# Selective state-space scan, pairwise message passing and routed expert layers

A Trainium2 kernel in raw Bass, and a series of changes to it. Each change is traced through the code, then its result is given.

Five engine programs run side by side in one block, ordered against each other by counted semaphores that instructions raise. The scan runs in two groups of four batch items. GpSimd's `front` splits `bcf` into the `parts` pieces and computes half of the small-argument polynomial. Then, for each state, the Tensor engine broadcasts rows into PSUM, Scalar forms `dA` and copies `Csb`, Vector forms `dBu` and scans, GpSimd multiplies by `Csb`, and the Tensor engine adds the products up in banks 4 to 7. A routed expert pass follows, then a message-passing phase over eight batch items with `NP` = 8 steps each, whose step semaphores come in pairs by step parity and whose counts come from `cnt`, and then a second expert pass.

## The inputs

The reference program's inputs, by name, type and shape:

~~~text
L0_attn_a_x: float32 [8, 256, 128]
L0_attn_a_Win: float32 [128, 512]
L0_attn_a_bin: float32 [512]
L0_attn_a_Wx: float32 [256, 40]
L0_attn_a_bx: float32 [40]
L0_attn_a_Wdt: float32 [8, 256]
L0_attn_a_bdt: float32 [256]
L0_attn_a_A_log: float32 [256, 16]
L0_attn_a_Dp: float32 [256]
L0_attn_a_Wout: float32 [256, 128]
L0_attn_a_bout: float32 [128]
L0_attn_b_ternary_factor_u: float32 [1024, 128]
L0_attn_b_ternary_factor_v: float32 [1024, 128]
L0_ffn_Wp1: float32 [128, 128]
L0_ffn_bp1: float32 [128]
L0_ffn_Wp2: float32 [128, 8]
L0_ffn_bp2: float32 [8]
L0_ffn_W1: float32 [8, 128, 256]
L0_ffn_b1: float32 [8, 256]
L0_ffn_W2: float32 [8, 256, 128]
L0_ffn_b2: float32 [8, 128]
L0_ffn_Wo: float32 [128, 128]
L0_ffn_bo: float32 [128]
~~~

## The kernel

This version passes the check below. Parts that the changes do not touch are left out, as marked.

~~~python
from contextlib import ExitStack
import concourse.bass as bass
from concourse import mybir
F32 = mybir.dt.float32
BF16 = mybir.dt.bfloat16
F32R = mybir.dt.float32r
U32 = mybir.dt.uint32
U8 = mybir.dt.uint8
ALU = mybir.AluOpType
ACT = mybir.ActivationFunctionType
AX = mybir.AxisListType.X
P = 128
E_CONST = 2.718281828459045
LOG1P_SPLIT = 2.0 ** -7
def wait(eng, sem, value):
    if not isinstance(value, int) or value > 0:
        eng.wait_ge(sem, value)
class Chain:
    def __init__(self, eng, sem, base):
        self.eng, self.sem, self.count = eng, sem, base
    def __call__(self, instruction):
        self.count = self.count + 1
        instruction.then_inc(self.sem, 1)
        self.eng.wait_ge(self.sem, self.count)
def build(nc, x_in, Win, bin_, Wx, bx, Wdt, bdt, A_log, Dp, Wout, bout, Uf, Vf,
          Wp1, bp1, Wp2, bp2, W1, b1, W2, b2, Wo, bo, out):
    B, S, D = x_in.shape
    DI, NS = A_log.shape
    RK = Wdt.shape[0]
    KD = DI // P
    HB = B // 2
    HT = HB * S
    NBK = HT // 512
    CR = Uf.shape[0]
    NP = CR // P
    R = 64
    E, _, FH = W1.shape
    SB = S // P
    SCALE = 0.03125
    NIN = 2 * DI // P
    NBC = 2 * NS
    PARTS = 3 * NBC
    ROWS = NIN + 2 * KD + 4
    CB_BIN, CB_DT, CB_DP = 0, NIN, NIN + KD
    CB_BOUT, CB_BO, CB_BP1, CB_BX = ROWS - 4, ROWS - 3, ROWS - 2, ROWS - 1
    assert D == P and S == 256 and NP == 8 and KD == 2 and E == 8 and FH == 2 * P and NBK == 2
    RT_STEPS = 10
    with ExitStack() as ctx:
        def sb(name, shape, dt=F32):
            return ctx.enter_context(nc.sbuf_tensor(name, shape, dt))
        def sem(name):
            return ctx.enter_context(nc.semaphore(name))
        ps = ctx.enter_context(nc.psum_tensor("ps", [P, 8 * 512], F32))
        def bank(i, n=512, at=0):
            return ps[:, 512 * i + at:512 * i + at + n]
# ... lines 56 to 97 left out
        with ExitStack() as scan_ctx:
            def early(name, shape, dt=F32):
                return scan_ctx.enter_context(nc.sbuf_tensor(name, shape, dt))
# ... lines 101 to 179 left out
        RT_A, RT_AT = 0, 2
        XH_A, XH_AT = 0, 2
        block = ctx.enter_context(nc.Block())
        def runtime(v):
            return not isinstance(v, int)
        def at(v, scale, n):
            return bass.ds(v * scale, n) if runtime(v) else slice(v * scale, v * scale + n)
        def prev_batch(b):
            return bass.ds(b * S - S, S) if runtime(b) else slice((b - 1) * S, b * S)
        snapped = {}
        def prepare(eng, b):
            snapped[eng.engine] = {c: eng.snap(4 * b + c) for c in range(6)} if runtime(b) else None
        def cnt(eng, b, p):
            c = p // 2 + 1
            return snapped[eng.engine][c] if runtime(b) else 4 * b + c
        @block.sync
        def _(sp):
            for g in range(2):
                sp.dma_start(xv[:, g * HB:(g + 1) * HB], x_dram[:, g * HB:(g + 1) * HB]).then_inc(ld_x[g], 16)
                if g == 0:
                    sp.dma_start(win[:], Win).then_inc(ld_mamba, 16)
            wx_v = Wx.rearrange("(k p) n -> p k n", p=P)
            for i in range(3):
                sp.dma_start(wx[:, :, i * NBC:(i + 1) * NBC], wx_v[:, :, RK:]).then_inc(ld_mamba, 16)
            sp.dma_start(wx[:, :, PARTS:], wx_v[:, :, 0:RK]).then_inc(ld_mamba, 16)
            sp.dma_start(wdt[PARTS:PARTS + RK, :], Wdt).then_inc(ld_mamba, 16)
            sp.dma_start(wout[:], Wout.rearrange("(k p) n -> p k n", p=P)).then_inc(ld_late, 16)
            sp.dma_start(wp1[:], Wp1).then_inc(ld_late, 16)
            sp.dma_start(wp2[:], Wp2).then_inc(ld_late, 16)
            sp.dma_start(bp2r[:], bp2.rearrange("(a e) -> a e", a=1)).then_inc(ld_late, 16)
            sp.dma_start(wo[:], Wo).then_inc(ld_late, 16)
            sp.dma_start(uvnat[:, 0], Uf.rearrange("(c p) d -> p c d", p=P)).then_inc(ld_nat, 16)
            sp.dma_start(uvnat[:, 1], Vf.rearrange("(c p) d -> p c d", p=P)).then_inc(ld_nat, 16)
            def load_expert(f, i):
                j = 4 * f + i
                chosen = []
                for s in range(2):
                    wait(sp, rt_idx, (RT_A + 2 if runtime(i) or i >= 2 else RT_A + 1) if f == 0 else RT_AT + 2 * i + s + 1)
                    chosen.append(sp.value_load(idx[0:1, at(2 * i + (f * B + s), 1, 1)], min_val=0, max_val=E - 1))
                for s in range(2):
                    e = chosen[s]
                    wait(sp, f_h, 2 * j - 1 + s)
                    sp.dma_start(w1s[:, s, :], W1[bass.ds(e, 1), :, :].rearrange("a p n -> p (a n)")).then_inc(w1_ld[s], 16)
                    sp.dma_start(b12s[:, at(2 * i + s, 1, 1), :], b12all[:, bass.ds(e, 1), :]).then_inc(w1_ld[s], 16)
                for s in range(2):
                    wait(sp, f_r, 2 * j - 1 + s)
                    sp.dma_start(w2s[:, s, :, :], W2[bass.ds(chosen[s], 1), :, :].rearrange("a (c p) n -> p (a c) n", p=P))\
                        .then_inc(w2_ld[s], 16)
            sp.wait_ge(k_b12c, 1)
            load_expert(0, 0)
            with sp.Fori(1, 4) as i:
                load_expert(0, i)
            load_expert(1, 0)
            with sp.Fori(1, 4) as i:
                load_expert(1, i)
                sp.wait_ge(fin_x, FIN_F2 + i)
                sp.dma_start(out_dram[:, bass.ds(2 * i - 2, 2)], xv[:, bass.ds(2 * i - 2, 2)]).then_inc(st_out, 16)
            sp.wait_ge(fin_x, FIN_F2 + 4)
            sp.dma_start(out_dram[:, B - 2:B], xv[:, B - 2:B]).then_inc(st_out, 16)
            sp.wait_ge(st_out, 16 * 4)
        @block.gpsimd
        def _(pool):
            k = Chain(pool, k_pool, 0)
            k(pool.memset(ident[:], 0.0))
            k(pool.affine_select(out=ident[:], in_=ident[:], compare_op=ALU.not_equal, fill=1.0, base=0,
                                 pattern=[[-1, P]], channel_multiplier=1))
            k(pool.memset(sel32[:], 0.0))
            for i in range(3):
                k(pool.affine_select(out=sel32[:], in_=sel32[:], compare_op=ALU.not_equal, fill=1.0,
                                     base=-NBC * i, pattern=[[-1, NBC]], channel_multiplier=1))
            k(pool.memset(neghalf[:], -0.5))
            k(pool.memset(econst[:], E_CONST))
            k(pool.memset(eps[:], 1e-5))
            k(pool.iota(iota8[:], pattern=[[1, E]], base=E, channel_multiplier=0, allow_small_or_imprecise_dtypes=True))
            def ln_rstd_(c, nb):
                n = SB * nb
                pool.wait_ge(ln_mv, c + 1)
                pool.tensor_tensor(veps[:, 0:n], mv[:, 0:n, 1], eps[:, 0:n], ALU.add).then_inc(ln_eps, 1)
                pool.wait_ge(ln_eps, c + 1)
                pool.tensor_tensor(rstd[:, 0:n], veps[:, 0:n], neghalf[:, 0:n], ALU.pow).then_inc(ln_rstd, 1)
            def rt_exp(r, nb):
                pool.wait_ge(rt_d, r + 1)
                pool.tensor_tensor(rt[:, 2, 0:nb], econst[:, 0:nb * E].rearrange("a (b e) -> a b e", e=E),
                                   rt[:, 1, 0:nb], ALU.pow).then_inc(rt_pow, 1)
# ... lines 264 to 266 left out
            def split_weights():
                pool.wait_ge(ld_nat, 32)
                pool.tensor_copy(uvnat_pair[0][:], uvnat[:]).then_inc(k_nat, 1)
                pool.wait_ge(k_nat, 1)
                pool.tensor_tensor(uvnat_pair[1][:], uvnat[:], uvnat_pair[0][:].bitcast(F32), ALU.subtract)\
                    .then_inc(k_natlow, 1)
            def split_stream(i):
                tok = slice(2 * i * S, (2 * i + 2) * S)
                pool.wait_ge(ln_hT, LN_F1 + i + 1)
                pool.tensor_copy(hT_pair[0][:, tok], hT[:, tok]).then_inc(k_split, 1)
                pool.wait_ge(k_split, i + 1)
                pool.tensor_tensor(hT_pair[1][:, tok], hT[:, tok], hT_pair[0][:, tok].bitcast(F32), ALU.subtract)\
                    .then_inc(k_hTlow, 1)
            def front(g):
                k_ = Chain(pool, m_partspool, 4 * g)
                pool.wait_ge(m_bcf, 2 * g + 2)
                k_(pool.tensor_copy(parts[:], bcf[0:PARTS, :]))
                k_(pool.tensor_tensor(res[:], bcf[0:PARTS, :], parts[:], ALU.subtract))
                k_(pool.tensor_copy(mid[2 * NBC:PARTS, :], res[2 * NBC:PARTS, :]))
                k_(pool.tensor_copy(parts[NBC:2 * NBC, :], res[NBC:2 * NBC, :]))
                pool.tensor_tensor(parts[2 * NBC:PARTS, :], res[2 * NBC:PARTS, :], mid[2 * NBC:PARTS, :], ALU.subtract)\
                    .then_inc(m_parts, 1)
                k_ = Chain(pool, m_polypool, 3 * g)
                pool.wait_ge(m_parts, g + 1)
                pool.wait_ge(m_e, 2 * g + 2)
                k_(pool.tensor_scalar(hC[:, 0], eb[:, 1], 1.0 / 3.0, -0.5, ALU.mult, ALU.add))
                k_(pool.tensor_tensor(hC[:, 1], hC[:, 0], eb[:, 1], ALU.mult))
                k_(pool.tensor_scalar(hC[:, 0], hC[:, 1], 1.0, None, ALU.add))
                pool.tensor_tensor(poly[:, 1], hC[:, 0], eb[:, 1], ALU.mult).then_inc(m_poly, 1)
                pool.wait_ge(m_poly, g + 1)
            def scan_step(J, r):
                for k in range(2):
                    pool.wait_ge(s_scan[r][k], J + 1)
                    if k == 0:
                        pool.wait_ge(s_Csb[r], J + 1)
                    wait(pool, s_sum[1 - r][k], J + r)
                    pool.tensor_tensor(hC[:, k], h[:, k], Csb[:, r], ALU.mult).then_inc(s_hC[r][k], 1)
            for g in range(2):
                J0 = g * NS // 2
                front(g)
                if g == 0:
                    split_weights()
                for r in range(2):
                    scan_step(J0, r)
                with pool.Fori(J0 + 1, J0 + NS // 2) as J:
                    for r in range(2):
                        scan_step(J, r)
                ln_rstd_(LN_A1 + g, HB)
                rt_exp(RT_A + g, HB)
            for i in range(4):
                ln_rstd_(LN_F1 + i, 2)
# ... lines 318 to 320 left out
            def qh_step(b, p):
                for i in range(2):
                    pool.wait_ge(a_tau[p % 2][i], cnt(pool, b, p))
                    wait(pool, a_pv[p % 2], cnt(pool, b, p - 2))
                    pool.sem_inc(pool_passed, 1)
                    pool.tensor_scalar(qh[:, p % 2, i].rearrange("p k s -> p (k s)"), tau[:, i], 0.5, 0.5,
                                       ALU.mult, ALU.add).then_inc(a_qh[p % 2][i], 1)
            def batch(b, first=False, last=False):
                prepare(pool, b)
                for p in range(NP):
                    if not (last and p == NP - 1):
                        qh_step(b, p + 1)
                    if not first and p == 1:
                        ln_rstd_(LN_AT - 1 + b, 1)
                    if not first and p == 5:
                        rt_exp(RT_AT - 1 + b, 1)
            qh_step(0, 0)
            batch(0, first=True)
            with pool.Fori(1, B - 1) as b:
                batch(b)
            batch(B - 1, last=True)
            ln_rstd_(LN_AT + B - 1, 1)
            rt_exp(RT_AT + B - 1, 1)
        @block.scalar
        def _(act):
# ... lines 346 to 358 left out
            act.dma_start(alog[:].rearrange("p (k n) -> p k n", k=KD), A_log.rearrange("(k p) n -> p k n", p=P))\
                .then_inc(ld_scan, 16)
            def ln_copy(c, nb, tok, src):
                act.wait_ge(ln_tp, c + 1)
                act.activation(hT[:, tok], src, ACT.Copy).then_inc(ln_hT, 1)
            def fin_copy(f, nb, src, bias, scale):
                wait(act, fin_xp, f)
                act.activation(gT[:, 0:nb * S], src, ACT.Identity, bias=bias, scale=scale).then_inc(fin_gT, 1)
            def rt_gelu(r, nb, src):
                act.wait_ge(rt_r1, r + 1)
                act.activation(g1[:, 0:nb], src, ACT.Gelu, bias=cols[:, CB_BP1:CB_BP1 + 1]).then_inc(rt_g, 1)
            act.wait_ge(k_rows, 1)
            act.copy(cols[:], bank(7, ROWS)).then_inc(k_cols, 1)
            act.wait_ge(k_b12, 1)
            act.copy(b12all[:].rearrange("p e c -> p c e"), bank(6, 3 * E).rearrange("p (c e) -> p c e", e=E))\
# ... lines 374 to 378 left out
            act.wait_ge(k_cols, 1)
            def scan_step(J, r, j, first=False):
                for k in range(2):
                    if first:
                        act.wait_ge(m_u, 2 * g + k + 1)
                    wait(act, s_scan[1 - r][k], J + r)
                    n = k * NS + r + 2 * j
                    act.activation(dA[:, k, :, 1:], delta[:, k].rearrange("p (b s) -> p b s", s=S)[:, :, 1:],
                                   ACT.Exp, scale=negA[:, at(n, 1, 1)]).then_inc(s_dA[r][k], 1)
                act.wait_ge(s_C[r], J + 1)
                wait(act, s_hC[r][1], J)
                act.copy(Csb[:, r], ps[:, 2 * 512:2 * 512 + HT]).then_inc(s_Csb[r], 1)
            for g in range(2):
                for t in range(2 * NIN):
# ... lines 393 to 409 left out
                for r in range(2):
                    scan_step(J0, r, 0, first=True)
                with act.Fori(1, NS // 2) as j:
                    for r in range(2):
                        scan_step(j + J0, r, j)
                act.wait_ge(fin_g, FIN_A + g + 1)
                fin_copy(FIN_A + g, HB, ps[:, 0:HT], cols[:, CB_BOUT:CB_BOUT + 1], 1.0)
                ln_copy(LN_A1 + g, HB, slice(g * HT, (g + 1) * HT), ps[:, 0:HT])
                rt_gelu(RT_A + g, HB, bank(2, HB))
            for i in range(8):
                low, w, c = i // 4, i // 2 % 2, i % 2
                act.wait_ge(k_uvf, i + 1)
                act.copy(uvfT[low][:, w, c * 512:(c + 1) * 512], bank(4 + i % 4)).then_inc(k_uvfT, 1)
            def ffn_gelu(f, i):
                j = 4 * f + i
                for s in range(2):
                    wait(act, f_r, 2 * j - 1 + s)
                    act.wait_ge(f_h, 2 * j + s + 1)
                    for c in range(2):
                        ins = act.activation(gf[:, s, c], bank(s, S, c * S), ACT.Gelu,
                                             bias=b12s[:, at(2 * i + s, 1, 1), c])
                    ins.then_inc(f_g, 1)
            def ffn_fin(f, fi):
                act.wait_ge(fin_g, fi - (B if f else 0) + 1)
                fin_copy(fi, 2, bank(3), bo3[:, 0:1], 0.3)
            ffn_gelu(0, 0)
            with act.Fori(1, 4) as i:
                ffn_fin(0, FIN_F1 + i - 1)
                ffn_gelu(0, i)
                ln_copy(LN_F1 + i - 1, 2, bass.ds(i * 2 * S - 2 * S, 2 * S), bank(7))
            ffn_fin(0, FIN_F1 + 3)
            def tanh_step(b, p):
                for i in range(2):
                    act.wait_ge(a_f[p % 2], cnt(act, b, p))
                    wait(act, a_qh[(p - 1) % 2][i], cnt(act, b, p - 1))
                    act.activation(tau[:, i], bank(i), ACT.Tanh, scale=0.5).then_inc(a_tau[p % 2][i], 1)
            def uvT_step(b, p):
                act.wait_ge(a_uv[p % 2], cnt(act, b, p))
                wait(act, a_nt[p % 2], cnt(act, b, p - 2))
                act.mul(uvT[:, p % 2], bank(5), SCALE).then_inc(a_uvT[p % 2], 1)
            def nat_step(b, p):
                act.wait_ge(a_nt[p % 2], cnt(act, b, p))
                wait(act, a_pv[p % 2], cnt(act, b, p - 2))
                act.copy(nat[:, p % 2].rearrange("p a c -> p (a c)"), bank(6)).then_inc(a_nat[p % 2], 1)
            def batch(b, first=False, last=False):
                prepare(act, b)
                for p in range(NP):
                    if not first:
                        if p == 3:
                            ln_copy(LN_AT - 1 + b, 1, prev_batch(b), bank(5, S))
                        if p == 4:
                            rt_gelu(RT_AT - 1 + b, 1, bank(5, 1))
                    if not (last and p == NP - 1):
                        tanh_step(b, p + 1)
                        if not (last and p == NP - 2):
                            uvT_step(b, p + 2)
                        nat_step(b, p + 1)
                    if not first and p == 0:
                        act.wait_ge(a_g[1], cnt(act, b, -1))
                        fin_copy(FIN_AT - 1 + b, 1, bank(7, S), 0.0, SCALE)
            uvT_step(0, 0)
            ln_copy(LN_F1 + 3, 2, slice(6 * S, 8 * S), bank(7))
            uvT_step(0, 1)
            tanh_step(0, 0)
            nat_step(0, 0)
            batch(0, first=True)
            with act.Fori(1, B - 1) as b:
                batch(b)
            batch(B - 1, last=True)
            act.wait_ge(a_g[1], cnt(act, B, -1))
            fin_copy(FIN_AT + B - 1, 1, bank(7, S), 0.0, SCALE)
            ln_copy(LN_AT + B - 1, 1, slice((B - 1) * S, B * S), bank(5, S))
            rt_gelu(RT_AT + B - 1, 1, bank(5, 1))
            ffn_gelu(1, 0)
            with act.Fori(1, 4) as i:
                ffn_fin(1, FIN_F2 + i - 1)
                ffn_gelu(1, i)
            ffn_fin(1, FIN_F2 + 3)
        @block.tensor
        def _(pe):
            def turn(dst, src, n=P):
                return pe.transpose(dst, src, ident[0:n, 0:n])
            def ln_turn(c, nb, dst):
                pe.wait_ge(ln_h, c + 1)
                for i in range(SB * nb):
                    ins = turn(dst[:, i * P:(i + 1) * P], hs[:, i * P:(i + 1) * P])
                ins.then_inc(ln_tp, 1)
            def fin_turn(f, nb, dst):
                pe.wait_ge(fin_gT, f + 1)
                for i in range(SB * nb):
                    ins = turn(dst[:, i * P:(i + 1) * P], gT[:, i * P:(i + 1) * P])
                ins.then_inc(fin_xp, 1)
            def rt_first(c, r, nb, b, dst):
                pe.wait_ge(ln_hT, c + 1)
                last = hTv[:, at(b, 1, nb), S - 1] if runtime(b) or nb == 1 else hTv[:, b:b + nb, S - 1]
                pe.matmul(dst[:, 0:nb], wp1[:], last, start=True, stop=True).then_inc(rt_r1, 1)
            def rt_second(r, nb, dst):
                pe.wait_ge(rt_g, r + 1)
                for i in range(nb):
                    ins = pe.matmul(dst[0:1, 64 + i * E:64 + (i + 1) * E], g1[:, i:i + 1], wp2[:], start=True, stop=True)
                ins.then_inc(rt_r2, 1)
            pe.wait_ge(k_pool, 2)
# ... lines 512 to 519 left out
            def bcast(J, r, j, which):
                if which == 0:
                    wait(pe, s_uB[1 - r][1], J + r)
                else:
                    wait(pe, s_Csb[1 - r], J + r)
                row = which * NS + r + 2 * j
                for nb in range(NBK):
                    ins = pe.matmul(bank(2 * which + nb), sel[:, at(row, 1, 1), :].rearrange("q a m -> q (a m)"),
                                    parts[:, nb * 512:(nb + 1) * 512], start=True, stop=True)
                ins.then_inc((s_B if which == 0 else s_C)[r], 1)
            def add_up(J, r, stop=False):
                for k in range(2):
                    pe.wait_ge(s_hC[r][k], J + 1)
                    for nb in range(NBK):
                        ins = pe.matmul(bank(4 + 2 * k + nb), ident[:], hC[:, k, nb * 512:(nb + 1) * 512],
                                        start=False, stop=stop)
                    ins.then_inc(s_sum[r][k], 1)
            for g in range(2):
# ... lines 538 to 555 left out
                for k in range(KD):
# ... lines 557 to 560 left out
                    ins.then_inc(m_dt, 1)
                pe.wait_ge(m_parts, g + 1)
                J0 = g * NS // 2
                pe.wait_ge(m_silu, 8 * g + 8)
# ... lines 565 to 577 left out
                with pe.Fori(1, NS // 2) as j:
                    J = pe.snap(j + J0)
# ... lines 580 to 607 left out
            def ffn_hidden(f, i):
                j = 4 * f + i
                for s in range(2):
                    pe.wait_ge(w1_ld[s], 32 * j + 32)
                    wait(pe, f_g, 2 * j - 1 + s)
                    for c in range(2):
                        ins = pe.matmul(bank(s, S, c * S), w1s[:, s, c * P:(c + 1) * P],
                                        hT[:, bass.ds(i * 2 * S + s * S, S) if runtime(i) else slice((2 * i + s) * S, (2 * i + s + 1) * S)],
                                        start=True, stop=True)
                    ins.then_inc(f_h, 1)
            def ffn_second(f, i):
                j = 4 * f + i
                for s in range(2):
                    pe.wait_ge(w2_ld[s], 16 * j + 16)
                    wait(pe, f_rT, 2 * j - 1 + s)
                    pe.wait_ge(f_g, 2 * j + s + 1)
                    for c in range(2):
                        ins = pe.matmul(bank(2 + 3 * s, S), w2s[:, s, c, :], gf[:, s, c], start=(c == 0), stop=(c == 1))
                    ins.then_inc(f_r, 1)
            def ffn_out(f, i):
                pe.wait_ge(f_rT, 2 * (4 * f + i) + 2)
                pe.matmul(bank(3), wo[:], rT[:], start=True, stop=True).then_inc(fin_g, 1)
# ... lines 630 to 632 left out
            with pe.Fori(1, 4) as i:
# ... lines 634 to 637 left out
                ffn_out(0, i)
            def split_matmul(dst, stationary, moving, start=True, stop=True):
                for n, (i, j) in enumerate(((0, 0), (0, 1), (1, 0))):
                    ins = pe.matmul(dst, stationary[i], moving[j], start=start and n == 0, stop=stop and n == 2)
                return ins
            def project(b, p):
                off = p // NP
                tok = bass.ds(b * S + off * S, S) if runtime(b) else slice((b + off) * S, (b + off + 1) * S)
                cols_p = slice((p % NP) * P, (p % NP + 1) * P)
                wait(pe, a_uvT[(p - 1) % 2], cnt(pe, b, p - 1))
                for w in range(2):
                    ins = split_matmul(bank(5, S, w * S), [a[:, w, cols_p] for a in uvfT],
                                       [a[:, tok] for a in hT_pair])
                ins.then_inc(a_pr[p % 2], 1)
            def messages(b, p):
                pe.wait_ge(a_uv[p % 2], cnt(pe, b, p))
                wait(pe, a_tau[(p - 1) % 2][1], cnt(pe, b, p - 1))
                for k in range(SB):
                    for i in range(2):
                        head = [uvT_pair[n][i * R:(i + 1) * R, p % 2] for n in range(2)]
                        ins = split_matmul(bank(i, S, k * S), [a[:, k * P:(k + 1) * P] for a in head],
                                           [a[:, S:2 * S] for a in head])
                ins.then_inc(a_f[p % 2], 1)
            def turn_uv(b, p):
                pe.wait_ge(a_uvT[p % 2], cnt(pe, b, p))
                wait(pe, a_nat[(p - 1) % 2], cnt(pe, b, p - 1))
                for i in range(4):
                    ins = turn(bank(6, P, i * P), uvT[:, p % 2, i * P:(i + 1) * P])
                ins.then_inc(a_nt[p % 2], 1)
            def turn_qh(b, p):
                wait(pe, a_qhT[(p - 1) % 2], cnt(pe, b, p - 1))
                for i in range(2):
                    pe.wait_ge(a_qh[p % 2][i], cnt(pe, b, p))
                    for k in range(SB):
                        for t in range(SB):
                            ins = turn(bank(2 + i, P, t * S + k * P), qh[:, p % 2, i, k, t * P:(t + 1) * P])
                ins.then_inc(a_t[p % 2], 1)
            def qhT_u(b, p):
                pe.wait_ge(a_nat[p % 2], cnt(pe, b, p))
                wait(pe, a_v12[(p - 1) % 2], cnt(pe, b, p - 1))
                for k in range(SB):
                    for i in range(2):
                        pe.matmul(ps[i * R:(i + 1) * R, 4 * 512 + S:5 * 512], nat[:, p % 2, k, i * R:(i + 1) * R],
                                  qh[:, p % 2, i, k, :], start=(k == 0), stop=(k == SB - 1))
            def qh_v(b, p):
                pe.wait_ge(a_qhT[p % 2], cnt(pe, b, p))
                for t in range(SB):
                    for i in range(2):
                        ins = pe.matmul(ps[i * R:(i + 1) * R, 4 * 512:4 * 512 + S], nat[:, p % 2, SB + t, i * R:(i + 1) * R],
                                        qhT[:, i, t, :], start=(t == 0), stop=(t == SB - 1))
                ins.then_inc(a_pv[p % 2], 1)
            def sum_pair(b, p):
                pe.wait_ge(a_v12[p % 2], cnt(pe, b, p))
                for w in range(2):
                    ins = split_matmul(bank(7, S), [a[:, w, p % NP, :] for a in uvnat_pair],
                                       [a[:, p % 2, w * S:(w + 1) * S] for a in v12T_pair],
                                       start=(p % NP == 0 and w == 0), stop=(p % NP == NP - 1 and w == 1))
                ins.then_inc(a_g[p % 2], 1)
            def batch(b, first=False, last=False):
                prepare(pe, b)
                for p in range(NP):
                    if not first:
                        if p in (1, 3, 4, 5):
                            pe.wait_ge(a_uvT[(p + 1) % 2], cnt(pe, b, p + 1))
                        if p == 1:
                            fin_turn(FIN_AT - 1 + b, 1, bank(5, S))
                        if p == 3:
                            ln_turn(LN_AT - 1 + b, 1, bank(5, S))
                        if p == 4:
                            rt_first(LN_AT - 1 + b, RT_AT - 1 + b, 1, b - 1, bank(5))
                        if p == 5:
                            rt_second(RT_AT - 1 + b, 1, bank(5))
                    if not (last and p == NP - 1):
                        messages(b, p + 1)
                    turn_qh(b, p)
                    qhT_u(b, p)
                    if not (first and p == 0):
                        sum_pair(b, p - 1)
                    if not (last and p >= NP - 2):
                        if not first:
                            if p == 1:
                                pe.wait_ge(fin_x, FIN_AT + b)
                            if p == 3:
                                pe.wait_ge(ln_hT, LN_AT + b)
                            if p == 4:
                                pe.wait_ge(rt_g, RT_AT + b)
                            if p == 5:
                                pe.wait_ge(rt_d, RT_AT + b)
                        project(b, p + 2)
                    qh_v(b, p)
                    if not (last and p == NP - 1):
                        turn_uv(b, p + 1)
            fin_turn(FIN_F1 + 3, 2, bank(4))
            pe.wait_ge(k_hTlow, 1)
            project(0, 0)
            ln_turn(LN_F1 + 3, 2, bank(7))
            project(0, 1)
            messages(0, 0)
            turn_uv(0, 0)
            pe.wait_ge(ln_hT, LN_F1 + 4)
            pe.wait_ge(k_hTlow, 4)
            batch(0, first=True)
            with pe.Fori(1, B - 1) as b:
                batch(b)
            batch(B - 1, last=True)
            sum_pair(B - 1, NP - 1)
            fin_turn(FIN_AT + B - 1, 1, bank(5, S))
            pe.wait_ge(fin_x, FIN_AT + B)
            ln_turn(LN_AT + B - 1, 1, bank(5, S))
            rt_first(LN_AT + B - 1, RT_AT + B - 1, 1, B - 1, bank(5))
            rt_second(RT_AT + B - 1, 1, bank(5))
            pe.wait_ge(rt_d, RT_AT + B)
            ffn_hidden(1, 0)
            ffn_second(1, 0)
            ffn_out(1, 0)
            with pe.Fori(1, 4) as i:
                ffn_hidden(1, i)
                fin_turn(FIN_F2 - 1 + i, 2, bank(4))
                ffn_second(1, i)
                ffn_out(1, i)
            fin_turn(FIN_F2 + 3, 2, bank(4))
        @block.vector
        def _(dve):
            def ln_stats(c, nb, blk):
                for i in range(SB * nb):
                    ins = dve.bn_stats(stats[:, i, :], x[:, blk(i)])
                ins.then_inc(ln_stat, 1)
                wait(dve, ln_h, c)
                dve.wait_ge(ln_stat, c + 1)
                dve.sem_inc(dve_passed, 1)
                for i in range(SB * nb):
                    ins = dve.bn_aggr(mv[:, i, :], stats[:, i, :])
                ins.then_inc(ln_mv, 1)
            def ln_norm(c, nb, blk, xh=None):
                wait(dve, ln_tp, c)
                dve.wait_ge(ln_rstd, c + 1)
                for i in range(SB * nb):
                    ins = dve.tensor_scalar(hs[:, i * P:(i + 1) * P], x[:, blk(i)], mv[:, i, 0:1], rstd[:, i:i + 1],
                                            ALU.subtract, ALU.mult)
                ins.then_inc(ln_h, 1)
                if xh is not None:
                    dve.wait_ge(ln_h, c + 1)
                    whole = blk(0, SB * nb)
                    dve.tensor_tensor(x[:, whole], x[:, whole], hs[:, 0:SB * nb * P], ALU.add).then_inc(ln_xh, 1)
            def fin_add(f, nb, tok, src):
                dve.wait_ge(fin_xp, f + 1)
                dve.tensor_tensor(x[:, tok], src, x[:, tok], ALU.add).then_inc(fin_x, 1)
                dve.wait_ge(fin_x, f + 1)
            def rt_logits(r, nb, src):
                k = Chain(dve, rt_chain, r * RT_STEPS)
                dve.wait_ge(rt_r2, r + 1)
                k(dve.tensor_tensor(rt[:, 0, 0:nb], src[0:1, 64:64 + nb * E].rearrange("a (b e) -> a b e", e=E),
                                    bp2r[:].unsqueeze(1).to_broadcast([1, nb, E]), ALU.add))
                k(dve.tensor_reduce(rs[:, 0, 0:nb], rt[:, 0, 0:nb], AX, ALU.max))
                dve.tensor_tensor(rt[:, 1, 0:nb], rt[:, 0, 0:nb], rs[:, 0, 0:nb].unsqueeze(2).to_broadcast([1, nb, E]),
                                  ALU.subtract).then_inc(rt_d, 1)
            def rt_choose(r, nb, col):
                k = Chain(dve, rt_chain, r * RT_STEPS + 2)
                dve.wait_ge(rt_pow, r + 1)
                k(dve.tensor_reduce(rs[:, 1, 0:nb], rt[:, 2, 0:nb], AX, ALU.add))
                k(dve.reciprocal(rs[:, 2, 0:nb], rs[:, 1, 0:nb]))
                k(dve.tensor_tensor(rt[:, 3, 0:nb], rt[:, 2, 0:nb], rs[:, 2, 0:nb].unsqueeze(2).to_broadcast([1, nb, E]),
                                    ALU.mult))
                k(dve.tensor_reduce(rs[:, 3, 0:nb], rt[:, 3, 0:nb], AX, ALU.max))
                k(dve.tensor_tensor(rt[:, 4, 0:nb], rt[:, 3, 0:nb], rs[:, 3, 0:nb].unsqueeze(2).to_broadcast([1, nb, E]),
                                    ALU.is_ge))
                k(dve.tensor_scalar(rt[:, 4, 0:nb], rt[:, 4, 0:nb], -float(E), None, ALU.mult))
                k(dve.tensor_tensor(rt[:, 5, 0:nb], rt[:, 4, 0:nb], iota8[:].unsqueeze(1).to_broadcast([1, nb, E]), ALU.add))
                k(dve.tensor_reduce(rs[:, 4, 0:nb], rt[:, 5, 0:nb], AX, ALU.min))
                dve.tensor_copy(idx[:, col], rs[:, 4, 0:nb]).then_inc(rt_idx, 1)
            def blocks(start, scale=1):
                def blk(i, n=1):
                    if runtime(start):
                        return bass.ds(start * P + i * P, n * P)
                    return slice((start + i) * P, (start + i + n) * P)
                return blk
            dve.memset(dA[:, :, :, 0], 0.0).then_inc(k_dve, 1)
            for g in range(2):
                dve.wait_ge(ld_x[g], 16)
                ln_stats(LN_A0 + g, HB, blocks(g * 2 * HB))
                ln_norm(LN_A0 + g, HB, blocks(g * 2 * HB))
            dve.wait_ge(k_cols, 1)
            dve.wait_ge(k_pool, 10)
            dve.tensor_scalar(bo3[:], cols[:, CB_BO:CB_BO + 1], 0.3, None, ALU.mult).then_inc(k_dve, 1)
            for k in range(KD):
                ins = dve.tensor_scalar(diagD[:, k, :], ident[:], cols[:, CB_DP + k:CB_DP + k + 1], None, ALU.mult)
            ins.then_inc(k_dve, 1)
            dve.wait_ge(k_expA, 1)
            dve.tensor_scalar(negA[:], negA[:], -1.0, None, ALU.mult).then_inc(k_dve, 1)
            def scan_step(J, r):
                for k in range(2):
                    if k == 0:
                        dve.wait_ge(s_B[r], J + 1)
                    wait(dve, s_scan[1 - r][k], J + r)
                    dve.tensor_tensor(dBu[:, k], ps[:, 0:HT], u[:, k], ALU.mult).then_inc(s_uB[r][k], 1)
                for k in range(2):
                    dve.wait_ge(s_dA[r][k], J + 1)
                    dve.wait_ge(s_uB[r][k], J + 1)
                    wait(dve, s_hC[1 - r][k], J + r)
                    dve.tensor_tensor_scan(h[:, k], dA[:, k].rearrange("p b s -> p (b s)"), dBu[:, k], 0.0,
                                           ALU.mult, ALU.add).then_inc(s_scan[r][k], 1)
            FRONT = 9
            for g in range(2):
                k_ = Chain(dve, m_chain, g * FRONT)
                for nb in range(NBK):
                    dve.wait_ge(m_xp, 2 * g + nb + 1)
                    dve.tensor_scalar(bcf[:, nb * 512:(nb + 1) * 512], ps[0:PARTS + RK, (4 + nb) * 512:(5 + nb) * 512],
                                      cols[0:PARTS + RK, CB_BX:CB_BX + 1], None, ALU.add).then_inc(m_bcf, 1)
                for k in range(KD):
                    dve.wait_ge(m_abs, 2 * g + k + 1)
                    dve.tensor_scalar(delta[:, k], ps[:, (4 + 2 * k) * 512:(6 + 2 * k) * 512],
                                      cols[:, CB_DT + k:CB_DT + k + 1], 0.0, ALU.add, ALU.max).then_inc(m_rel, 1)
                for k in range(KD):
                    dve.wait_ge(m_e, 2 * g + k + 1)
                    e = eb[:, k]
                    k_(dve.tensor_scalar(small[:], e, LOG1P_SPLIT, None, ALU.is_lt))
                    if k == 0:
                        k_(dve.tensor_scalar(dBu[:, 0], e, 1.0 / 3.0, -0.5, ALU.mult, ALU.add))
                        k_(dve.tensor_tensor(dBu[:, 1], dBu[:, 0], e, ALU.mult))
                        k_(dve.scalar_tensor_tensor(out=poly[:, 0], in0=dBu[:, 1], scalar=1.0, in1=e, op0=ALU.add,
                                                    op1=ALU.mult))
                    else:
                        dve.wait_ge(m_poly, g + 1)
                    dve.wait_ge(m_ln, 2 * g + k + 1)
                    k_(dve.copy_predicated(lnb[:, k], small[:], poly[:, k]))
                    k_(dve.tensor_tensor(delta[:, k], delta[:, k], lnb[:, k], ALU.add))
                    dve.tensor_tensor(u[:, k], delta[:, k], xs[:, k], ALU.mult).then_inc(m_u, 1)
                dve.wait_ge(m_u, 2 * g + 2)
                J0 = g * NS // 2
# ... lines 867 to 871 left out
                for k in range(KD):
                    dve.wait_ge(s_sum[1][k], J0 + NS // 2)
                    dve.tensor_tensor(yT[:, k], ps[:, (4 + 2 * k) * 512:(6 + 2 * k) * 512], zs[:, k], ALU.mult)\
                        .then_inc(m_y, 1)
                fin_add(FIN_A + g, HB, slice(g * HT, (g + 1) * HT), ps[:, 2 * 512:2 * 512 + HT])
# ... lines 877 to 882 left out
            def ffn_bias(f, i):
                j = 4 * f + i
                for s in range(2):
                    if s == 0:
                        wait(dve, fin_g, 2 + j)
                    dve.wait_ge(f_r, 2 * j + s + 1)
                    dve.tensor_scalar(rT[:, s * S:(s + 1) * S], bank(2 + 3 * s, S), b12s[:, at(2 * i + s, 1, 1), 2],
                                      None, ALU.add).then_inc(f_rT, 1)
            ffn_bias(0, 0)
            dve.wait_ge(ln_xh, XH_A + 2)
# ... lines 893 to 899 left out
            def uv_step(b, p):
                wait(dve, a_f[p % 2], cnt(dve, b, p - 2))
                dve.wait_ge(a_pr[p % 2], cnt(dve, b, p))
                dve.tensor_scalar(uvT_pair[0][:, p % 2], bank(5), SCALE, None, ALU.mult).then_inc(a_uvh[p % 2], 1)
                dve.wait_ge(a_uvh[p % 2], cnt(dve, b, p))
                dve.scalar_tensor_tensor(out=uvT_pair[1][:, p % 2], in0=bank(5), scalar=SCALE,
                                         in1=uvT_pair[0][:, p % 2].bitcast(F32), op0=ALU.mult, op1=ALU.subtract)\
                    .then_inc(a_uv[p % 2], 1)
            def batch(b, first=False, last=False):
                prepare(dve, b)
                prev = blocks(b * 2 - 2)
                for p in range(NP):
                    if not first and p == 1:
                        fin_add(FIN_AT - 1 + b, 1, prev_batch(b), bank(5, S))
                    wait(dve, a_pv[(p - 1) % 2], cnt(dve, b, p - 1))
                    dve.wait_ge(a_t[p % 2], cnt(dve, b, p))
                    for i in range(2):
                        ins = dve.tensor_copy(qhT[:, i].rearrange("p k s -> p (k s)"), bank(2 + i))
                    ins.then_inc(a_qhT[p % 2], 1)
                    if not first:
                        if p == 1:
                            ln_stats(LN_AT - 1 + b, 1, prev)
                        if p == 2:
                            ln_norm(LN_AT - 1 + b, 1, prev, xh=True)
                        if p == 5:
                            rt_logits(RT_AT - 1 + b, 1, bank(5))
                        if p == 6:
                            rt_choose(RT_AT - 1 + b, 1, bass.ds(b + (B - 1), 1) if runtime(b) else slice(B + b - 1, B + b))
                    if not (last and p >= NP - 2):
                        uv_step(b, p + 2)
                    wait(dve, a_g[p % 2], cnt(dve, b, p - 2))
                    dve.wait_ge(a_pv[p % 2], cnt(dve, b, p))
                    dve.tensor_copy(v12T_pair[0][:, p % 2], bank(4)).then_inc(a_v12h[p % 2], 1)
                    dve.wait_ge(a_v12h[p % 2], cnt(dve, b, p))
                    dve.tensor_tensor(v12T_pair[1][:, p % 2], bank(4), v12T_pair[0][:, p % 2].bitcast(F32), ALU.subtract)\
                        .then_inc(a_v12[p % 2], 1)
# ... lines 936 to 953 left out
_INS = ['L0_attn_a_x', 'L0_attn_a_Win', 'L0_attn_a_bin', 'L0_attn_a_Wx', 'L0_attn_a_bx', 'L0_attn_a_Wdt',
# ... lines 955 to 957 left out
def kernel(**inputs):
# ... lines 959 to 963 left out
    for name in _INS:
        a = np.ascontiguousarray(inputs[name])
        arrays[f"in_{name}"] = a
        args.append(nc.dram_tensor(f"in_{name}", a.shape, mybir.dt.from_np(a.dtype), kind="ExternalInput").ap())
    out = nc.dram_tensor("out_x", inputs['L0_attn_a_x'].shape, F32, kind="ExternalOutput").ap()
# ... lines 969 to 972 left out
~~~

## The check

Each version is built for the chip and then run in the instruction-level simulator with its race detector on. The run must end, and the outputs must be finite and agree with the reference within bounds. A version can fail by a data race (a PSUM bank conflict among them), a semaphore race, a deadlock, NaN or inf, wrong values, a read of memory that it has not written, or a refusal by the build. The simulator fills memory that was never written with NaN and refuses most reads of bytes that still belong to an earlier tile.

## Change 1, to the kernel above

~~~diff
--- before.py
+++ after.py
@@ -287,13 +287,11 @@
                 pool.tensor_tensor(parts[2 * NBC:PARTS, :], res[2 * NBC:PARTS, :], mid[2 * NBC:PARTS, :], ALU.subtract)\
                     .then_inc(m_parts, 1)
                 k_ = Chain(pool, m_polypool, 3 * g)
-                pool.wait_ge(m_parts, g + 1)
                 pool.wait_ge(m_e, 2 * g + 2)
                 k_(pool.tensor_scalar(hC[:, 0], eb[:, 1], 1.0 / 3.0, -0.5, ALU.mult, ALU.add))
                 k_(pool.tensor_tensor(hC[:, 1], hC[:, 0], eb[:, 1], ALU.mult))
                 k_(pool.tensor_scalar(hC[:, 0], hC[:, 1], 1.0, None, ALU.add))
                 pool.tensor_tensor(poly[:, 1], hC[:, 0], eb[:, 1], ALU.mult).then_inc(m_poly, 1)
-                pool.wait_ge(m_poly, g + 1)
             def scan_step(J, r):
                 for k in range(2):
                     pool.wait_ge(s_scan[r][k], J + 1)
@@ -836,7 +834,7 @@
                     wait(dve, s_hC[1 - r][k], J + r)
                     dve.tensor_tensor_scan(h[:, k], dA[:, k].rearrange("p b s -> p (b s)"), dBu[:, k], 0.0,
                                            ALU.mult, ALU.add).then_inc(s_scan[r][k], 1)
-            FRONT = 9
+            FRONT = 10
             for g in range(2):
                 k_ = Chain(dve, m_chain, g * FRONT)
                 for nb in range(NBK):
~~~

This change drops GpSimd's waits on `m_parts` and `m_poly` in `front`, and raises `FRONT`, the per-group base of the Vector engine's `m_chain` count, from 9 to 10. Two things are to be checked: whether `scan_step` overwrites `hC[:, 0]` only after the `poly[:, 1]` product has read it, and whether `FRONT` equals the number of `m_chain` increments made in each group.

In each group's first step, `act.copy(Csb[:, r], ...)` follows Scalar's `act.wait_ge(m_u, 2 * g + k + 1)` for k = 1, and Vector raises that count only after `dve.wait_ge(m_poly, g + 1)`. GpSimd's `pool.wait_ge(s_Csb[r], J + 1)` precedes its `hC[:, 0]` write, so this place holds.

Vector's front makes six `k_` calls for k = 0 and three for k = 1: nine, against `FRONT = 10`. Group 1's first call would wait for 11 with ten increments made. Group 0 has base 0, and a third place breaks there first.

The last `parts` subtract reads `res` and `mid` on rows `2 * NBC` to `PARTS - 1`. Cores take 16 rows each from the instruction's first row, so core 0 reads the first 16 rows from `2 * NBC` on. The next `tensor_scalar` reads `eb[:, 1]` on 128 rows from row 0, so another core reads those rows. The Trainium skill ("GPSIMD Engine Reference") says consecutive Pool instructions are no barrier between cores. The subtract raises only `m_parts`; the remaining wait, `m_e`, counts `eb` halves. Two cores can read one slice at once, a race.

Verdict: it fails with a data race.

Result: the version failed with a data race.

~~~text
RaceCondition: Serialization hazard (Pool instruction with Q7 core 0 reading SBUF partitions 64-79 then Pool instruction with Q7 core 4 reading SBUF partitions 64-79): the earlier instruction is Pool instruction #25 and engine Pool is only synchronized with Pool instructions through #24 when the current instruction issues; two Q7 cores both reading, or both writing, the same 16 SBUF partitions at the same time can corrupt data and hang the Pool engine (seen on trn2 hardware). Make the Pool engine wait for the earlier instruction's completion before it issues the current one.
Earlier instruction:
[cut]
~~~

## Change 2, to the kernel above

~~~diff
--- before.py
+++ after.py
@@ -293,7 +293,6 @@
                 k_(pool.tensor_tensor(hC[:, 1], hC[:, 0], eb[:, 1], ALU.mult))
                 k_(pool.tensor_scalar(hC[:, 0], hC[:, 1], 1.0, None, ALU.add))
                 pool.tensor_tensor(poly[:, 1], hC[:, 0], eb[:, 1], ALU.mult).then_inc(m_poly, 1)
-                pool.wait_ge(m_poly, g + 1)
             def scan_step(J, r):
                 for k in range(2):
                     pool.wait_ge(s_scan[r][k], J + 1)
~~~

This change removes GpSimd's own wait on `m_poly` at the end of `front`, leaving the increment on the `poly[:, 1]` product in place. Two things are to be checked: whether the first `scan_step` of each group writes `hC[:, 0]` only after that product has finished reading it, and whether the Vector engine's `copy_predicated` reads `poly[:, 1]` only after `m_poly` reports it written.

The product reads `hC[:, 0]`, writes `poly[:, 1]` and raises `m_poly`. The next writer of `hC[:, 0]` is the k = 0 multiply of `scan_step(J0, 0)`, behind `pool.wait_ge(s_Csb[r], J + 1)`. Scalar raises that count with `act.copy(Csb[:, r], ...)`, issued after `act.wait_ge(m_u, 2 * g + k + 1)` has passed for k = 1. The second `m_u` increment of a group comes from Vector's `u[:, 1]` product, issued after `dve.wait_ge(m_poly, g + 1)`. So the write still follows the product's completion. In group 0 `split_weights` comes between; its copy of `uvnat` starts at row 0 on 128 rows, as the product does, so each core keeps its own rows.

`copy_predicated(lnb[:, k], small[:], poly[:, k])` for k = 1 stands behind the same Vector wait, for 1 and then 2. One product per group makes exactly those increments. The Trainium skill ("GPSIMD Engine Reference") says an instruction completes when all eight cores' writes have landed, so `poly[:, 1]` is whole when read.

Verdict: it passes the check.

Result: the version passed the check.

## Change 3, to the kernel above

~~~diff
--- before.py
+++ after.py
@@ -454,15 +454,16 @@
             def batch(b, first=False, last=False):
                 prepare(act, b)
                 for p in range(NP):
+                    if not (last and p == NP - 1):
+                        tanh_step(b, p + 1)
+                    if not (last and p >= NP - 2):
+                        uvT_step(b, p + 2)
                     if not first:
                         if p == 3:
-                            ln_copy(LN_AT - 1 + b, 1, prev_batch(b), bank(5, S))
+                            ln_copy(LN_AT - 1 + b, 1, prev_batch(b), bank(6, S))
                         if p == 4:
-                            rt_gelu(RT_AT - 1 + b, 1, bank(5, 1))
+                            rt_gelu(RT_AT - 1 + b, 1, bank(6, 1))
                     if not (last and p == NP - 1):
-                        tanh_step(b, p + 1)
-                        if not (last and p == NP - 2):
-                            uvT_step(b, p + 2)
                         nat_step(b, p + 1)
                     if not first and p == 0:
                         act.wait_ge(a_g[1], cnt(act, b, -1))
@@ -696,19 +697,20 @@
             def batch(b, first=False, last=False):
                 prepare(pe, b)
                 for p in range(NP):
-                    if not first:
-                        if p in (1, 3, 4, 5):
-                            pe.wait_ge(a_uvT[(p + 1) % 2], cnt(pe, b, p + 1))
-                        if p == 1:
-                            fin_turn(FIN_AT - 1 + b, 1, bank(5, S))
-                        if p == 3:
-                            ln_turn(LN_AT - 1 + b, 1, bank(5, S))
-                        if p == 4:
-                            rt_first(LN_AT - 1 + b, RT_AT - 1 + b, 1, b - 1, bank(5))
-                        if p == 5:
-                            rt_second(RT_AT - 1 + b, 1, bank(5))
                     if not (last and p == NP - 1):
                         messages(b, p + 1)
+                    if not (last and p >= NP - 2):
+                        project(b, p + 2)
+                    if not first and p in (1, 3, 4, 5):
+                        pe.wait_ge(a_nat[p % 2], cnt(pe, b, p))
+                        if p == 1:
+                            fin_turn(FIN_AT - 1 + b, 1, bank(6, S))
+                        if p == 3:
+                            ln_turn(LN_AT - 1 + b, 1, bank(6, S))
+                        if p == 4:
+                            rt_first(LN_AT - 1 + b, RT_AT - 1 + b, 1, b - 1, bank(6))
+                        if p == 5:
+                            rt_second(RT_AT - 1 + b, 1, bank(6))
                     turn_qh(b, p)
                     qhT_u(b, p)
                     if not (first and p == 0):
~~~

This change reorders Scalar and Tensor work in `batch`, inserts an earlier `project(b, p + 2)`, and moves their in-loop finish, norm and router steps from `bank(5)` to `bank(6)`. Two things are to be checked: whether the Vector engine's `fin_add` and `rt_logits` read the bank that the Tensor engine writes, and whether `project` runs once per pair, so that `a_pr` matches `cnt`.

The Tensor engine's `fin_turn(FIN_AT - 1 + b, 1, bank(6, S))` and router steps now write bank 6. Vector's `fin_add(FIN_AT - 1 + b, 1, prev_batch(b), bank(5, S))` and `rt_logits(RT_AT - 1 + b, 1, bank(5))` still read bank 5, so they take the wrong data. Both stand under `if not first`, so this starts with batch 1; batch 0 breaks sooner.

The added `project(b, p + 2)` follows `messages`, and the call after `sum_pair` remains, so each pair that `batch` projects is projected twice. The prologue's `project(0, 0)` leaves `a_pr[0]` at 1. In batch 0 at p = 0 the early `project(0, 2)` makes it 2 and the later one 3. Vector's `uv_step(0, 2)` waits for `cnt` = 2 // 2 + 1 = 2, which the early call meets, and then reads `bank(5)`.

The later call waits only for `a_uvT[1]` at 1, already needed by the early call, and `turn_qh` and `qhT_u` between the two calls do not wait for that read either. It writes bank 5 on the same 128 rows while Vector may be reading. The Trainium skill ("PSUM — Partial Sum Buffer") says the hardware does not arbitrate such accesses: a bank conflict.

Verdict: it fails with a data race.

Result: the version failed with a data race.

~~~text
PsumBankConflict: PSUM bank conflict (core 0): DVE READ(ps) and the earlier PE WRITE(ps) both use PSUM bank 5, partitions 0-31, and nothing orders them: the earlier instruction is PE instruction #530 and engine DVE is only synchronized with PE instructions through #520. Two engines may not access one 2048-byte PSUM bank within the same 32-partition quadrant at the same time, reads included and whether or not their bytes overlap (here partitions 0-127 on PE and 0-127 on DVE): the bank is one single-ported RAM per partition and the hardware does not arbitrate. On trn2 the NEFF runs to completion and NRT reports TRAINIUM_NC_ERROR_TYPE_PSUM_COLLISION (NRT_EXEC_COMPLETED_WITH_ERR, code 1004), a colliding read can return corrupted data and a colliding Activation or DVE write is mostly dropped; measured for every pairing of a PE write, an Activation read or write and a DVE read or write in one block, clean across quadrants and across banks. Order the two with a semaphore wait, or put them on different banks. (neuron-cc's scheduler fences such pairs, in a pass concourse does not run; Tile serializes the accesses to each PSUM bank.)
[cut]
~~~
